# A change to a kernel

A Trainium2 kernel in raw Bass. Each change is traced through the code before it is run; then its result is given, and at the end why.

## The inputs

From the reference program:

~~~python
kernel_name = 'mk_seq_preln_d2_jaxref_r8_110f9f'
~~~

The reference program's inputs, by name, type and shape:

~~~text
L0_attn_hidden_states: float32 [2, 512, 512]
L0_attn_wq: float32 [4096, 512]
L0_attn_wk: float32 [1024, 512]
L0_attn_wv: float32 [1024, 512]
L0_attn_wo: float32 [512, 4096]
L0_ffn_gate_t: int32 [1792, 512]
L0_ffn_up_t: int32 [1792, 512]
L0_ffn_down_t: int32 [512, 1792]
L0_ffn_gate_s: float32 [1792]
L0_ffn_up_s: float32 [1792]
L0_ffn_down_s: float32 [512]
L1_attn_w_qkv: float32 [1536, 512]
L1_attn_b_qkv: float32 [1536]
L1_attn_w_out: float32 [512, 512]
L1_attn_b_out: float32 [512]
L1_ffn_A: float32 [64, 16, 512]
L1_ffn_B: float32 [64, 512, 16]
L1_ffn_Wr: float32 [64, 512]
~~~

## The kernel

This version passes the check below. Parts that the changes do not touch are left out, as marked.

~~~python
from contextlib import ExitStack
import numpy as np
import concourse.bass as bass
from concourse import mybir
P = 128
F32 = mybir.dt.float32
F32R = mybir.dt.float32r
I32 = mybir.dt.int32
ALU = mybir.AluOpType
ACT = mybir.ActivationFunctionType
BATCH, SEQ, D = 2, 512, 512
TOK = BATCH * SEQ
NT = TOK // P
DC = D // P
QT = SEQ // P
HEADS0, KV0, HD0 = 32, 8, 128
PER_KV = HEADS0 // KV0
# ... lines 18 to 29 left out
        self.dram, self.x, self.ident = dram, x, ident
        self.xT_hi, self.xT_lo = xT_hi, xT_lo
        self.ident_in, self.ln_loaded, self.ln_semaphores = ident_in, ln_loaded, ln_semaphores
        self.stats, self.moments = stats, moments
def wait(engine, semaphore, value):
    if isinstance(value, int) and value <= 0:
        return
    engine.wait_ge(semaphore, value)
def product(nc, out, left, right, start, stop):
    nc.tensor.matmul(out, left[0], right[0], start=start, stop=False)
    nc.tensor.matmul(out, left[0], right[1], start=False, stop=False)
    return nc.tensor.matmul(out, left[1], right[0], start=False, stop=stop)
LN_SEMAPHORES = ("stats_done", "moments_done", "var_done", "root_done", "inverse_done", "normal_done",
                 "turned_done", "hi_done", "lo_done")
def take_moments(nc, dve, m, number, t):
    stats_done, moments_done = m.ln_semaphores[:2]
    nc.vector.bn_stats(m.stats[:, t, :], m.x[:, t, :]).then_inc(stats_done, 1)
    dve.wait_ge(stats_done, number * NT + t + 1)
    nc.vector.bn_aggr(m.moments[:, t, :], m.stats[:, t, :]).then_inc(moments_done, 1)
class LayerNorm:
    def __init__(self, nc, m, ctx, number, parts_before, parts, normal, turned, load=None):
# ... lines 51 to 53 left out
        self.shifted, self.deviation, self.inverse = (
            ctx.enter_context(nc.sbuf_tensor(f"ln{number}_{what}", [P, NT], F32)) for what in ("shifted", "deviation", "inverse"))
# ... lines 56 to 70 left out
        at = self.columns(part)
        nc.vector.tensor_scalar(self.shifted[:, at], self.moments[:, at, 1], EPS, None, ALU.add).then_inc(var_done, 1)
    def invert(self, dve, part):
        nc, m, count = self.nc, self.m, self.parts_before + part + 1
        _, _, _, root_done, inverse_done, _, _, _, _ = m.ln_semaphores
        at = self.columns(part)
# ... lines 77 to 107 left out
        at = self.columns(part)
# ... lines 109 to 140 left out
SIDE = {0: "keys", 1: "values", 2: "out", 3: "out", 4: "keys", 5: "values", 6: "out", 7: "out"}
PIECES = [("wk", 0, 1), ("wq", 0, 2), ("wv", 0, 2), ("wq", 1, 3), ("wo", 0, 4), ("wo", 1, 4), ("wo", 2, 5),
# ... lines 143 to 148 left out
OUTPUTS = [x for s in range(GROUP) for x in
           ([(s, "out", 0), (s, "out", 1)] if SIDE[s] == "out" else []) + [(s, "attend", 0)]]
def attention0_phase(nc, m, ctx, block, base, ffn):
    dram = m.dram
    def at(what, shape, offset, dt=F32):
# ... lines 154 to 156 left out
    def sem(what):
        return ctx.enter_context(nc.semaphore(f"a0_{what}"))
    by_cos, by_sin, rotated = (at(what, [P, SEQ], 2048 * w) for w, what in enumerate(("by_cos", "by_sin", "rotated")))
    cos_q, sin_q, cos_k, sin_k = (at(what, [P, SEQ], 6144 + 2048 * w) for w, what in enumerate(("cos_q", "sin_q", "cos_k", "sin_k")))
    values_turned = at("values_turned", [P, SEQ], 14336)
    attended = pair("attended", [P, BATCH, PER_KV, SEQ], 2 * CHUNK, 16384)
    wo = pair("wo", [P, PER_KV, D], 6 * CHUNK, 8192)
    keys = pair("keys", [P, BATCH, SEQ], 8 * CHUNK, 4096)
    values = pair("values", [P, BATCH, QT, HD0], 9 * CHUNK, 4096)
    probsT = pair("probsT", [P, 2, SEQ], 10 * CHUNK, 4096)
    probs = at("probs", [P, 2, SCORE_AT[QT]], 11 * CHUNK)
    wk = pair("wk", [P, DC, HD0], 11 * CHUNK + 10240, 2048)
    wv = pair("wv", [P, DC, HD0], 11 * CHUNK + 14336, 2048)
    small = 11 * CHUNK + 18432
    query = pair("query", [P, 4, SEQ], GATE_AT, 8192)
# ... lines 172 to 174 left out
    wq = pair("wq", [P, PER_KV, DC, HD0], RAW_AT, 8192)
# ... lines 176 to 180 left out
    piece_hi, piece_split = sem("piece_hi"), sem("piece_split")
# ... lines 182 to 189 left out
    attend_made, attended_hi, attended_split = sem("attend_made"), sem("attended_hi"), sem("attended_split")
# ... lines 191 to 203 left out
    def piece_count(g, what, which):
        names = [x[:2] for x in PIECES]
        return len(FIRST_PIECES) + len(PIECES) * g + names.index((what, which)) + 1
# ... lines 207 to 211 left out
        if what in ("keys", "values"):
# ... lines 213 to 223 left out
        at = PROJECTIONS.index((s, what)) - 2
        gb = g if at >= 0 else g - 1
        sb_, before = PROJECTIONS[at]
# ... lines 227 to 233 left out
        at = OUTPUTS.index((s, what, half)) - 2
# ... lines 235 to 251 left out
    def _(sp):
# ... lines 253 to 257 left out
        for c, (what, which) in enumerate(FIRST_PIECES):
# ... lines 259 to 268 left out
        def group(g, last):
            for c, (what, which, _) in enumerate(PIECES):
# ... lines 271 to 273 left out
                done = len([x for x in PIECES[:c] if x[0] == "wo"]) if last else c
# ... lines 275 to 284 left out
    def _(pool):
# ... lines 286 to 325 left out
        for c, (what, which) in enumerate(FIRST_PIECES[:SLOTS]):
# ... lines 327 to 335 left out
        def group(g, last):
            for s in range(GROUP):
# ... lines 338 to 341 left out
                for c, (what, which, step) in enumerate(PIECES):
# ... lines 343 to 347 left out
                    if last:
                        done = len([x for x in PIECES[:c] if x[0] == "wo"])
                        before = (2 if slot == 0 else 1) + len(
                            [x for x in range(c) if (len(FIRST_PIECES) + x) % SLOTS == slot and PIECES[x][0] == "wo"])
                    else:
                        done = c
# ... lines 354 to 364 left out
    def _(pe):
# ... lines 366 to 369 left out
        def make_query(g, s, chunks):
            u = (s + 3) % GROUP
            b, j = u // PER_KV, u % PER_KV
            bank = projection_bank(g, s, "query")
# ... lines 374 to 390 left out
        def make_keys(g, s):
            b = 1 if s < 4 else 0
            bank = projection_bank(g, s, "keys")
# ... lines 394 to 399 left out
        def make_values(g, s):
            b = 1 if s < 4 else 0
            bank = projection_bank(g, s, "values")
# ... lines 403 to 411 left out
                last = nc.tensor.transpose(ps_proj[:, projection_bank(g, s, "values"), t * P:(t + 1) * P],
                                           values_turned[:, t * P:(t + 1) * P], m.ident[:])
            last.then_inc(values_placed, 1)
        def score(g, s, place):
# ... lines 416 to 420 left out
            if place == 0:
                wait(pe, rotation_split, query_rotation(gu, u))
                if u == 0:
                    wait(pe, rotation_split, rotation(gu - 1, 4, "keys"))
                elif u == PER_KV:
                    wait(pe, rotation_split, rotation(gu, 0, "keys"))
# ... lines 427 to 429 left out
            product(nc, ps_score[:, place % 2, 0:P * (i + 1)], q, k, True, True).then_inc(score_made, 1)
# ... lines 431 to 439 left out
        def attend(g, u, t):
            n = GROUP * g + u
            b = u // PER_KV
            bank = OUTPUTS.index((u, "attend", 0)) % 2
# ... lines 444 to 451 left out
        def make_out(g, s, half):
            b = 1 if s < 4 else 0
            t = 2 * (s % 2) + half
            bank = OUTPUTS.index((s, "out", half)) % 2
            gw = g - 1 if b else g
            wait_output_bank(pe, g, s, "out", half)
            if half == 0 and s in (2, 6):
                wait(pe, attended_split, GROUP * gw + PER_KV * (b + 1))
            for j in range(PER_KV):
                if half == 0 and s in (2, 6):
                    wait(pe, piece_split, weights_ready("wo", j, gw))
                at = slice(t * P, (t + 1) * P)
                last = product(nc, ps_out[:, bank, :], (attended[0][:, b, j, at], attended[1][:, b, j, at]),
                               (wo[0][:, j, :], wo[1][:, j, :]), j == 0, j == PER_KV - 1)
            last.then_inc(out_made, 1)
        def step(g, s):
            n = GROUP * g + s
            if present(g, s, "score"):
                score(g, s, 0)
                score(g, s, 1)
            if present(g, s, "attend"):
                turn(n, s, 0)
                turn(n, s, 1)
            if present(g, s, SIDE[s]):
                if SIDE[s] == "out":
                    make_out(g, s, 0)
                    make_out(g, s, 1)
                elif SIDE[s] == "keys":
                    make_keys(g, s)
                else:
                    make_values(g, s)
            if present(g, s, "score"):
                score(g, s, 2)
                score(g, s, 3)
            if present(g, s, "query"):
                make_query(g, s, [0, 1])
            if SIDE[s] == "values" and present(g, s, "values"):
                place_values(g, s)
            if present(g, s, "attend"):
                attend(g, s, 0)
                turn(n, s, 2)
                attend(g, s, 1)
                turn(n, s, 3)
            if present(g, s, "query"):
                make_query(g, s, [2, 3])
            if present(g, s, "attend"):
                attend(g, s, 2)
                attend(g, s, 3)
# ... lines 500 to 525 left out
    def _(dve):
# ... lines 527 to 538 left out
        def mask(g, s, place):
# ... lines 540 to 555 left out
            nc.vector.tensor_tensor_reduce(
                out=probs[:, slot, at:at + w], in0=src, in1=causal[:, SEQ - w:SEQ], scale=-float(HD0) ** -0.5,
                scalar=-LOWEST, op0=ALU.add, op1=ALU.min, accum_out=least[:, slot, i:i + 1]).then_inc(score_masked, 1)
# ... lines 559 to 564 left out
        def rotate(g, s, what):
            bank = projection_bank(g, s, what)
# ... lines 567 to 576 left out
        def add_out(g, s, h):
            t = (1 if s < 4 else 0) * QT + 2 * (s % 2) + h
            count = out_count(g, s, h)
            dve.wait_ge(out_made, count)
            wait(dve, out_added, count - QT)
            nc.vector.tensor_tensor(m.x[:, t, :], ps_out[:, OUTPUTS.index((s, "out", h)) % 2, :],
                                    m.x[:, t, :], ALU.add).then_inc(out_added, 1)
        def split_values(g, s):
            b = 1 if s < 4 else 0
            dve.wait_ge(values_hi, values_count(g, s))
            nc.vector.tensor_tensor(values[1][:, b], ps_proj[:, projection_bank(g, s, "values"), :].rearrange(
                "p (t d) -> p t d", t=QT), values[0][:, b].bitcast(F32), ALU.subtract).then_inc(values_split, 1)
# ... lines 589 to 591 left out
        def step(g, s):
            n = GROUP * g + s
            if present(g, s, "score"):
                mask(g, s, 0)
                mask(g, s, 1)
            if present(g, s, "attend"):
                split_turned(g, s, 0)
                split_turned(g, s, 1)
            side = SIDE[s] if present(g, s, SIDE[s]) else None
            if side == "out":
                add_out(g, s, 0)
                add_out(g, s, 1)
            if present(g, s, "score"):
                mask(g, s, 2)
                mask(g, s, 3)
            if side == "keys":
                rotate(g, s, "keys")
            if present(g, s, "attend"):
                split_turned(g, s, 2)
            if present(g, s, "score"):
                invert(g, s)
            if present(g, s, "attend"):
                split_turned(g, s, 3)
            if side == "values":
                split_values(g, s)
            if present(g, s, "query"):
                rotate(g, s, "query")
            if present(g, s, "attend"):
                b, j = s // PER_KV, s % PER_KV
                dve.wait_ge(attended_hi, n + 1)
                nc.vector.tensor_tensor(attended[1][:, b, j, :], ps_out[:, OUTPUTS.index((s, "attend", 0)) % 2, :],
                                        attended[0][:, b, j, :].bitcast(F32), ALU.subtract).then_inc(attended_split, 1)
# ... lines 624 to 673 left out
    def _(act):
# ... lines 675 to 701 left out
        def turn_values(g, s):
            act.wait_ge(values_made, values_count(g, s))
            nc.scalar.copy(values_turned[:], ps_proj[:, projection_bank(g, s, "values"), :]).then_inc(values_copied, 1)
# ... lines 705 to 710 left out
        def step(g, s):
            n = GROUP * g + s
            if present(g, s, "attend"):
                round_turned(g, s, 0)
                round_turned(g, s, 1)
            if present(g, s, "score"):
                exponent(g, s, 0)
                exponent(g, s, 1)
            side = SIDE[s] if present(g, s, SIDE[s]) else None
            if side == "values":
                turn_values(g, s)
            if present(*step_before(g, s), "query"):
                round_rotated(*step_before(g, s), "query")
            if present(g, s, "score"):
                exponent(g, s, 2)
                exponent(g, s, 3)
            if present(g, s, "attend"):
                round_turned(g, s, 2)
                round_turned(g, s, 3)
            if side == "values":
                round_values(g, s)
            if present(g, s, "score"):
                slot = (s + 1) % 2
                act.wait_ge(total_inverted, n + 2)
                for i in range(QT):
                    tile = probs[:, slot, SCORE_AT[i]:SCORE_AT[i + 1]]
                    nc.scalar.activation(tile, tile, ACT.Copy, scale=inverse[:, slot, i:i + 1]).then_inc(probs_ready, 1)
            if side == "keys":
                round_rotated(g, s, "keys")
            if present(g, s, "attend"):
                b, j = s // PER_KV, s % PER_KV
                act.wait_ge(attend_made, 4 * n + 4)
                wait(act, out_made, NT * g if b else NT * g - PER_KV)
                nc.scalar.copy(attended[0][:, b, j, :],
                               ps_out[:, OUTPUTS.index((s, "attend", 0)) % 2, :]).then_inc(attended_hi, 1)
# ... lines 746 to 768 left out
class Ffn0:
    def __init__(self, nc, m, ctx, base):
        self.nc, self.m = nc, m
        def at(what, shape, offset, dt=F32):
            return nc.alloc_sbuf_tensor_at(f"f0_{what}", shape, dt, offset=base + offset)
        def sem(what):
            return ctx.enter_context(nc.semaphore(f"f0_{what}"))
# ... lines 776 to 786 left out
        self.ps_gate = ctx.enter_context(nc.psum_tensor("ps_gate", [P, 2, 512], F32))
        self.ps_up = ctx.enter_context(nc.psum_tensor("ps_up", [P, 2, 512], F32))
        self.ps_out = ctx.enter_context(nc.psum_tensor("ps_out", [P, QT, 512], F32))
# ... lines 790 to 793 left out
        self.made, self.silu_done, self.hidden_made = sem("made"), sem("silu_done"), sem("hidden_made")
# ... lines 795 to 817 left out
    def split_hi(self, act, f, k, use):
        for w, hi in enumerate((self.gate[0][:, k], self.up[0][:, k], self.down[0][:, f, :])):
            act.wait_ge(self.raw_in[k][w], 16 * use)
            if w == 0:
                wait(act, self.made, 2 * f - 2)
# ... lines 823 to 828 left out
    def scalar(self, act):
        nc = self.nc
        def chunk(f, k, use, last=False):
            if not last:
                self.split_hi(act, f + 1, 1 - k, use + k)
            for b in range(BATCH):
                q = 2 * f + b
                act.wait_ge(self.columns_copied, f + 1)
                act.wait_ge(self.made, q + 1)
# ... lines 838 to 874 left out
        def chunk(f, k, last=False):
# ... lines 876 to 896 left out
    def add_out(self, dve, t):
# ... lines 898 to 901 left out
        nc.vector.tensor_tensor(m.x[:, t, :], m.x[:, t, :], self.hidden[:, t % 2, :], ALU.add).then_inc(self.out_added, 1)
        dve.wait_ge(self.out_added, t + 1)
        take_moments(nc, dve, m, 2, t)
    def tensor(self, pe, bank_read, reads):
        nc, m, gate, up, down, hidden0 = self.nc, self.m, self.gate, self.up, self.down, self.hidden0
        def make(f, k, b):
# ... lines 908 to 918 left out
            last.then_inc(self.made, 1)
# ... lines 920 to 943 left out
    def second_sequence(self, pe, t, chunks):
        nc, down, hidden1 = self.nc, self.down, self.hidden1
        at = slice((t - QT) * P, (t - QT + 1) * P)
        for f in chunks:
            mm = product(nc, self.out_bank(t), (hidden1[0][:, f, at], hidden1[1][:, f, at]),
# ... lines 949 to 951 left out
            elif t == NT - 1:
                mm.then_inc(self.chunk_free, 1)
CHUNK = 4 * D * 4
GATE_AT = FC * CHUNK
RAW_AT = GATE_AT + 16384
# ... lines 957 to 962 left out
HPC = P // HD1
CHUNKS1 = HEADS1 // HPC
STEPS1 = 2 * HPC
UNITS1 = CHUNKS1 * STEPS1
PAIRS = HPC // 2
# ... lines 968 to 974 stand in the diff
        return nc.alloc_sbuf_tensor_at(f"a1_{what}", shape, dt, offset=base + offset)
    def pair(what, shape, offset, size):
        return at(f"{what}_hi", shape, offset, F32R), at(f"{what}_lo", shape, offset + size, F32R)
    def sem(what):
        return ctx.enter_context(nc.semaphore(f"a1_{what}"))
    stacked_q = at("stacked_q", [P, BATCH, PAIRS, 2, SEQ], 0, F32R)
    stacked_k = at("stacked_k", [P, BATCH, PAIRS, SEQ], 4 * CHUNK, F32R)
    values = at("values", [P, BATCH, QT, HPC, 2, HD1], 6 * CHUNK, F32R)
    values_turned = at("values_turned", [P, SEQ], 7 * CHUNK)
    out_bias = at("out_bias", [P, D], 7 * CHUNK + 2048)
    attended = pair("attended", [P, SEQ], 7 * CHUNK + 4096, 2048)
    probs = at("probs", [P, 4, SCORE_AT[QT]], 8 * CHUNK)
    probsT = pair("probsT", [P, 2, SCORE_AT[QT]], 8 * CHUNK + 20480, 10240)
    wq, wk, wv = (pair(what, [P, DC, P], GATE_AT + 4096 * w, 2048) for w, what in enumerate(("wq", "wk", "wv")))
    wo = pair("wo", [P, D], GATE_AT + 12288, 2048)
# ... lines 990 to 993 left out
    query, keys = pair("query", [P, SEQ], HIDDEN0_AT, 2048), pair("keys", [P, SEQ], HIDDEN0_AT + 4096, 2048)
# ... lines 995 to 997 left out
    bias = at("bias", [P, 3, CHUNKS1], SMALL_AT + 192)
# ... lines 999 to 1002 left out
    ps_score, ps_turn, ps_side = ffn.ps_gate, ffn.ps_out, ffn.ps_out[:, 3, :]
    ps_attend = ffn.ps_up[:, 0, :]
    ps_back = ffn.ps_up[:, 1, :].rearrange("p (t n) -> p t n", t=QT)
    raw_in = [sem(f"{w}_in") for w in ("wq", "wk", "wv", "wo")]
    query_out, keys_out, stacked_q_in, stacked_k_in = sem("query_out"), sem("keys_out"), sem("stacked_q_in"), sem("stacked_k_in")
    bias_in, causal_in, out_bias_in = sem("bias_in"), sem("causal_in"), sem("out_bias_in")
    pick_in, zeros_set, stack_zero = [sem(f"pick_in{b}") for b in range(BATCH)], sem("zeros_set"), sem("stack_zero")
    wait_passed, wait_passed_sp = sem("wait_passed"), sem("wait_passed_sp")
# ... lines 1011 to 1016 stand in the diff
    total_inverted, attend_summed, result_made = sem("total_inverted"), sem("attend_summed"), sem("result_made")
# ... lines 1018 to 1048 stand in the diff
        at = ("wq", "wk", "wv").index(what)
        return at + 1 if isinstance(c, int) and c == 0 else 3 + 4 * (c - 1) + at + 1
    def unit(c, s, ahead):
        c, u = (c, s + ahead) if s + ahead < STEPS1 else (c + 1, s + ahead - STEPS1)
        return (c, u) if not isinstance(c, int) or 0 <= c < CHUNKS1 else None
    def result_period(c, s):
        return 2 * c - 1 + s // 8 if s % 8 == 1 and (not isinstance(c, int) or (1 <= c if s < 8 else 0 <= c < CHUNKS1)) else None
    def each_chunk(engine, step):
        step(-1, STEPS1 - 2)
        step(-1, STEPS1 - 1)
        for s in range(STEPS1):
            step(0, s)
        with engine.Fori(1, CHUNKS1 - 1) as c:
            for s in range(STEPS1):
                step(c, s)
        for s in range(STEPS1):
            step(CHUNKS1 - 1, s)
        for s in range(8):
            step(CHUNKS1, s)
    DMAS_Q, DMAS_K = 6, 4
    spill_q = nc.dram_tensor("a1_spill_q", (BATCH, 2, P, SEQ), F32).ap()
    spill_k = nc.dram_tensor("a1_spill_k", (BATCH, 2, P, SEQ), F32).ap()
# ... lines 1071 to 1073 left out
    def read_back(pool, c, s):
        what, b = SIDE1[s % 8], batch_of(s)
        p = period(c, s)
        wait(pool, score_made, 4 * HPC * (p - 1))
        wait(pool, query_out if what == "query" else keys_out, 2 * 16 * (p + 1))
        pool.sem_inc(wait_passed_pool, 1)
        if what == "query":
            for place, part in enumerate((0, 0, 1)):
                for e in range(2):
                    rows = spill_q[b, part].rearrange("(a e d) n -> e d a n", a=PAIRS, e=2)
                    at = 32 * place + HD1 * e
                    pool.dma_start(stacked_q[at:at + HD1, b, :, e, :], rows[e]).then_inc(stacked_q_in, 16)
        else:
            for place, part in enumerate((0, 1, 0)):
                rows = spill_k[b, part].rearrange("(a r) n -> r a n", a=PAIRS)
                pool.dma_start(stacked_k[32 * place:32 * place + 32, b], rows).then_inc(stacked_k_in, 16)
            pool.dma_start(stacked_k[96:P, b].rearrange("p a n -> p (a n)"),
                             dram["slope"][c if s < 8 else c + 1]).then_inc(stacked_k_in, 16)
    @block.sync
    def _(sp):
# ... lines 1094 to 1100 left out
        def write_out(c, s):
            what, b = SIDE1[s % 8], batch_of(s)
            wait(sp, operand_split, operand_count(c, s))
            sp.sem_inc(wait_passed_sp, 1)
            if what == "query":
                wait(sp, stacked_q_in, 16 * DMAS_Q * (period(c, s) - 1))
            else:
                wait(sp, stacked_k_in, 16 * DMAS_K * (period(c, s) - 1))
            for part in range(2):
                src, dst, done = (query, spill_q, query_out) if what == "query" else (keys, spill_k, keys_out)
                sp.dma_start(dst[b, part], src[part][:].bitcast(F32)).then_inc(done, 16)
        def load(c, what, of):
            w = ("wq", "wk", "wv", "wo").index(what)
            wait(sp, piece_split, piece_count(of - 1, what))
            sp.sem_inc(wait_passed_sp, 1)
            sp.dma_start(raw[:, w, :], dram[what + "1"][of]).then_inc(raw_in[w], 16)
        def chunk(c):
            write_out(c, 0)
            if not isinstance(c, int) or c < CHUNKS1 - 1:
                for what in ("wq", "wk", "wv"):
                    load(c, what, c + 1)
# ... lines 1122 to 1134 stand in the diff
        chunk(CHUNKS1 - 1)
    @block.gpsimd
    def _(pool):
        pool.wait_ge(ffn.weights_split, 3 * FC)
        nc.gpsimd.memset(zeros[:], 0.0).then_inc(zeros_set, 1)
        pool.wait_ge(zeros_set, 1)
        def split(landed, count, what):
            w = ("wq", "wk", "wv", "wo").index(what)
            pair_ = (wq, wk, wv, wo)[w]
            src, zero = raw[:, w, :], zeros[:]
            if what != "wo":
                src, zero = (x.rearrange("p (c n) -> p c n", c=DC) for x in (src, zero))
            pool.wait_ge(raw_in[w], 16 * landed)
            nc.gpsimd.tensor_tensor(pair_[0][:], src, zero, ALU.add).then_inc(piece_hi, 1)
            pool.wait_ge(piece_hi, count)
            nc.gpsimd.tensor_tensor(pair_[1][:], src, pair_[0][:].bitcast(F32), ALU.subtract).then_inc(piece_split, 1)
        def add_out_bias():
            pool.wait_ge(out_bias_in, 16)
            pool.wait_ge(m.ln_semaphores[LN_SEMAPHORES.index("normal_done")], 3 * NT)
            for t in range(NT):
                nc.gpsimd.tensor_tensor(m.x[:, t, :], m.x[:, t, :], out_bias[:], ALU.add).then_inc(bias_added, 1)
        def chunk(c):
            more = not isinstance(c, int) or c < CHUNKS1 - 1
            first = isinstance(c, int) and c == 0
            if first:
# ... lines 1160 to 1177 stand in the diff
            pool.dma_start(stacked_q[96:P, b].rearrange("p a e n -> p (a e n)"),
                           dram["pick"][:, b * 2 * PAIRS * SEQ:(b + 1) * 2 * PAIRS * SEQ]).then_inc(pick_in[b], 16)
            nc.gpsimd.memset(stacked_q[0:96, b].rearrange("p a e n -> p (a e n)").bitcast(F32), 0.0).then_inc(stack_zero, 1)
            pool.wait_ge(stack_zero, b + 1)
        pool.wait_ge(ffn.made, 2 * FC)
# ... lines 1183 to 1221 stand in the diff
                wait(pe, stacked_q_in, 16 * DMAS_Q * (2 * cu + b + 1))
                wait(pe, stacked_k_in, 16 * DMAS_K * (2 * cu + b + 1))
            wait(pe, score_masked, 4 * n + i - 1)
            nc.tensor.matmul(ps_score[:, i % 2, 0:P * (i + 1)], stacked_q[:, b, j // 2, j % 2, i * P:(i + 1) * P],
                             stacked_k[:, b, j // 2, 0:P * (i + 1)], start=True, stop=True).then_inc(score_made, 1)
        def turn(cu, u, t):
            n = STEPS1 * cu + u
# ... lines 1229 to 1231 left out
            for k in ((t,) if t < 2 else (2, 3)):
                for i in range(k, QT):
                    at = SCORE_AT[i] + k * P
                    to = KEY_AT[k] - TURNED_AT[t] + (i - k) * P
                    last = nc.tensor.transpose(ps_turn[:, t, to:to + P], probs[:, u % 4, at:at + P], m.ident[:])
            last.then_inc(turned, 1)
        def attend(cu, u, part):
# ... lines 1239 to 1245 stand in the diff
                last = nc.tensor.matmul(
                    ps_attend[0:2 * HD1, k * P:SEQ], values[:, b, k, j].rearrange("p h d -> p (h d)"),
                    probsT[part][:, u % 2, KEY_AT[k]:KEY_AT[k] + SEQ - k * P],
# ... lines 1249 to 1257 stand in the diff
                wait(pe, result_made, four)
            for t in range(QT):
                last = nc.tensor.transpose(ps_back[:, t], gathered[:, t * P:(t + 1) * P], m.ident[:])
            last.then_inc(gathered_turned, 1)
        def turn_result(p):
            wait(pe, result_made, 2 * p + 2)
            for t in range(QT):
                last = nc.tensor.transpose(ps_back[:, t], result[:, t].rearrange("p j d -> p (j d)"), m.ident[:])
            last.then_inc(result_turned, 1)
        half = FC // 2
        ffn.tensor(pe, bank_read, reads)
        ffn.second_sequence(pe, 4, range(FC))
        ffn.second_sequence(pe, 5, range(half))
# ... lines 1271 to 1283 stand in the diff
                turn(*turning, 0)
                turn(*turning, 1)
            if scoring:
                score(*scoring, 0)
                score(*scoring, 1)
            if turning:
                turn(*turning, 2)
            if attending:
                attend(*attending, 0)
            if scoring:
                score(*scoring, 2)
                score(*scoring, 3)
# ... lines 1296 to 1312 stand in the diff
    @block.vector
    def _(dve):
        ffn.vector(dve)
        for t in range(QT):
# ... lines 1317 to 1327 left out
        def add_bias(c, s):
            what = side(c, s)
            of = c + 1 if what == "query" or s >= 8 else c
            add = bias[:, 0 if what == "query" else 1, bass.ds(of, 1)]
            dve.wait_ge(side_made, side_count(c, s))
            wait(dve, operand_split, operand_count(c, s) - 2)
            if what == "query":
                nc.vector.tensor_scalar(biased_q[:], ps_side, add, None, ALU.add).then_inc(side_read, 1)
            else:
                nc.vector.tensor_scalar(biased_k[:], ps_side, add, None, ALU.add).then_inc(side_read, 1)
# ... lines 1338 to 1352 left out
        def split_turned(cu, u, t):
            at = slice(TURNED_AT[t], TURNED_AT[t] + TURNED_WIDTH[t])
            dve.wait_ge(turned_hi, 3 * (STEPS1 * cu + u) + t + 1)
            nc.vector.tensor_tensor(probsT[1][:, u % 2, at], ps_turn[:, t, 0:TURNED_WIDTH[t]],
                                    probsT[0][:, u % 2, at].bitcast(F32), ALU.subtract).then_inc(turned_split, 1)
        def divide(cu, u):
            half, count = u // 4 % 2, 4 * cu + u // 4 + 1
            wait(dve, gathered_turned, count)
            nc.vector.reciprocal(inverse[:], total[:, half]).then_inc(total_inverted, 1)
            nc.vector.tensor_reduce(summed[:].rearrange("p i j d -> p (i j) d"),
                                    ps_back.rearrange("p i (j h d) -> p (i j) d h", j=4, h=2),
                                    mybir.AxisListType.X, ALU.add).then_inc(attend_summed, 1)
            dve.wait_ge(total_inverted, count)
            dve.wait_ge(attend_summed, count)
            nc.vector.tensor_tensor(result[:, :, 4 * half:4 * half + 4, :], summed[:],
                                    inverse[:].unsqueeze(3).to_broadcast((P, QT, 4, HD1)), ALU.mult).then_inc(result_made, 1)
        def step(c, s):
            scoring, turning = unit(c, s, 3), unit(c, s, 1)
            c1, s1, side1 = earlier(c, s, 1)
            c2, s2, side2 = earlier(c, s, 2)
            last_steps = isinstance(c, int) and c == CHUNKS1
            if s == 5 and unit(c, s, 0):
                wait(dve, attended_split, 2 * c)
                nc.vector.tensor_copy(value_bias[:], bias[:, 2, bass.ds(c, 1)]).then_inc(value_bias_set, 1)
            if s % 4 == 1 and unit(c2, s2, 0):
# ... lines 1378 to 1395 stand in the diff
            if at_once and side1 in ("query", "keys"):
                split_operand(c1, s1)
            if not at_once and side2 in ("query", "keys"):
                split_operand(c2, s2)
            if scoring:
                mask(*scoring, 0)
                mask(*scoring, 1)
            if turning:
                split_turned(*turning, 0)
                split_turned(*turning, 1)
            if side1 == "spread":
                b = batch_of(s1)
                dve.wait_ge(values_hi, period(c1, s1) + 1)
                heads = values[:, b].rearrange("p t j h d -> p (t j) h d")
                nc.vector.tensor_tensor(heads[:, :, 1, :], ps_side.rearrange("p (n d) -> p n d", d=HD1),
                                        heads[:, :, 0, :].bitcast(F32), ALU.subtract).then_inc(side_read, 1)
            if result_period(c1, s1) is not None:
                p = result_period(c1, s1)
                dve.wait_ge(value_bias_set, c1 + 1 if s1 >= 8 else c1)
                dve.wait_ge(attended_hi, p + 1)
                nc.vector.scalar_tensor_tensor(attended[1][:], ps_back.rearrange("p t n -> p (t n)"), value_bias[:],
                                               attended[0][:].bitcast(F32), ALU.add, ALU.subtract).then_inc(attended_split, 1)
            if scoring:
                mask(*scoring, 2)
# ... lines 1420 to 1426 stand in the diff
        norm.shift(dve, 1)
        dve.wait_ge(causal_in, 16)
        step(-1, 13)
# ... lines 1430 to 1436 stand in the diff
        each_chunk(dve, step)
    @block.scalar
    def _(act):
# ... lines 1440 to 1442 left out
        def exponent(cu, u, i):
            n = STEPS1 * cu + u
            tile = probs[:, u % 4, SCORE_AT[i]:SCORE_AT[i + 1]]
            if i == 0 and u % 4 == 0:
                wait(act, total_inverted, 4 * cu + u // 4 - 1)
# ... lines 1448 to 1450 left out
        def round_turned(cu, u, t):
            n = STEPS1 * cu + u
            at = slice(TURNED_AT[t], TURNED_AT[t] + TURNED_WIDTH[t])
# ... lines 1454 to 1457 left out
        def gather(cu, u):
# ... lines 1459 to 1461 left out
            act.wait_ge(attend_made, STEPS1 * cu + u + 1)
            nc.scalar.copy(gathered[rows], ps_attend[0:2 * HD1]).then_inc(attend_read, 1)
        def round_operand(c, s):
            what = side(c, s)
            src, hi = (biased_q, query[0]) if what == "query" else (biased_k, keys[0])
            wait(act, query_out if what == "query" else keys_out, 2 * 16 * period(c, s))
            act.wait_ge(side_read, side_count(c, s))
            nc.scalar.copy(hi[:], src[:]).then_inc(operand_hi, 1)
        def step(c, s):
            masked, turning = unit(c, s, 2), unit(c, s, 1)
            c1, s1, side1 = earlier(c, s, 1)
            if masked:
                exponent(*masked, 0)
                exponent(*masked, 1)
            if turning:
                for t in range(3):
                    round_turned(*turning, t)
            if side1 == "values":
                act.wait_ge(side_made, side_count(c1, s1))
                nc.scalar.copy(values_turned[:], ps_side).then_inc(side_read, 1)
            elif side1 == "spread":
                act.wait_ge(side_made, side_count(c1, s1))
                heads = values[:, batch_of(s1)].rearrange("p t j h d -> p (t j) h d")
                nc.scalar.copy(heads[:, :, 0, :], ps_side.rearrange("p (n d) -> p n d", d=HD1)).then_inc(values_hi, 1)
            if result_period(c1, s1) is not None:
                act.wait_ge(value_bias_set, c1 + 1 if s1 >= 8 else c1)
                act.wait_ge(result_turned, result_period(c1, s1) + 1)
                nc.scalar.activation(attended[0][:], ps_back.rearrange("p t n -> p (t n)"), ACT.Identity,
                                     bias=value_bias[:]).then_inc(attended_hi, 1)
            if masked:
                exponent(*masked, 2)
                exponent(*masked, 3)
            if unit(c, s, 0):
# ... lines 1495 to 1505 stand in the diff
    dram = m.dram
    with ExitStack() as ctx:
        def sb(what, shape, dt=F32):
            return ctx.enter_context(nc.sbuf_tensor(f"moe_{what}", shape, dt))
        def pair(what, shape):
            return sb(f"{what}_hi", shape, F32R), sb(f"{what}_lo", shape, F32R)
        def sem(what):
            return ctx.enter_context(nc.semaphore(f"moe_{what}"))
        KC = KR // P
        down_raw = sb("down_raw", [P, DC, KR])
        up_raw = sb("up_raw", [P, KC, D])
        router_raw = sb("router_raw", [P, DC, EXPERTS])
        zeros = sb("zeros", [P, D])
        down, up, router = pair("down", [P, DC, KR]), pair("up", [P, KC, D]), pair("router", [P, DC, EXPERTS])
# ... lines 1520 to 1531 left out
        ps_score = ctx.enter_context(nc.psum_tensor("moe_ps_score", [P, 512], F32))
        ps_rank = ctx.enter_context(nc.psum_tensor("moe_ps_rank", [P, 2, 2, 512], F32))
        ps_turn = ctx.enter_context(nc.psum_tensor("moe_ps_turn", [P, 2, 512], F32))
        ps_out = ctx.enter_context(nc.psum_tensor("moe_ps_out", [P, 512], F32))
        router_in, down_in, up_in = sem("router_in"), [sem(f"down_in{i}") for i in range(DC)], [sem(f"up_in{i}") for i in range(2)]
# ... lines 1537 to 1548 left out
        def _(pool):
            nc.gpsimd.memset(zeros[:], 0.0).then_inc(zeros_set, 1)
            pool.wait_ge(zeros_set, 1)
            for k in range(KC):
                if k % 4 == 0:
                    pool.wait_ge(up_in[k // 4], 16)
                nc.gpsimd.tensor_tensor(up[0][:, k, :], up_raw[:, k, :], zeros[:], ALU.add).then_inc(up_hi, 1)
# ... lines 1556 to 1558 left out
        def _(sp):
# ... lines 1560 to 1567 left out
            sp.wait_ge(stored, 16 * NT)
        @block.tensor
        def _(pe):
# ... lines 1571 to 1603 left out
            def make_out(t):
                if t >= 1:
                    pe.wait_ge(added, t)
                for k in range(KC):
                    if k % 4 == 0:
                        pe.wait_ge(turned_split, 2 * t + k // 4 + 1)
                        if t == 0:
                            pe.wait_ge(up_split, k + 4)
                    last = product(nc, ps_out[:], [x[:, t % 2, k, :] for x in ranksT], [x[:, k, :] for x in up], k == 0, k == KC - 1)
                last.then_inc(out_made, 1)
# ... lines 1614 to 1623 left out
        def _(dve):
# ... lines 1625 to 1628 left out
            def pick(t):
# ... lines 1630 to 1645 left out
                nc.vector.tensor_tensor_reduce(out=gated[:, k, :], in0=expd[:, k, :], in1=chosen[:, k, :], scale=1.0, scalar=0.0,
                                               op0=ALU.mult, op1=ALU.add, accum_out=total[:, k:k + 1]).then_inc(gates_made, 1)
# ... lines 1648 to 1668 left out
            for t in range(NT):
# ... lines 1670 to 1680 left out
                nc.vector.tensor_tensor(m.x[:, t, :], ps_out[:], m.x[:, t, :], ALU.add).then_inc(added, 1)
# ... lines 1682 to 1710 left out
def program(nc, dram, out):
    with ExitStack() as ctx:
        def sb(what, shape, dt=F32):
            return ctx.enter_context(nc.sbuf_tensor(what, shape, dt))
        m = Model(dram=dram, x=sb("x", [P, NT, D]), ident=sb("ident", [P, P]),
                  xT_hi=sb("xT_hi", [P, DC, TOK], F32R), xT_lo=sb("xT_lo", [P, DC, TOK], F32R),
                  ident_in=ctx.enter_context(nc.semaphore("ident_in")),
                  ln_loaded=[ctx.enter_context(nc.semaphore(f"ln_loaded{t}")) for t in range(NT)],
                  ln_semaphores=[ctx.enter_context(nc.semaphore(f"ln_{what}")) for what in LN_SEMAPHORES],
                  stats=sb("stats", [P, NT, 6]), moments=sb("moments", [P, NT, 2]))
        with ExitStack() as layers:
            base = nc.sbuf_base
            base += -base % 32
            layers.enter_context(nc.sbuf_tensor("arena", [P, (ARENA + 32) // 4], F32))
# ... lines 1725 to 1791 left out
~~~

## The check

Each version is built for the chip and then run in the instruction-level simulator with its race detector on. The run must end, and the outputs must be finite and agree with the reference within bounds. A version can fail by a data race, a semaphore race, a deadlock, NaN or inf, wrong values, a read of memory that it has not written, or a refusal by the build. The simulator fills memory that was never written with NaN and refuses most reads of bytes that still belong to an earlier tile.

## Change 1, to the kernel above

~~~diff
--- before.py
+++ after.py
@@ -968,7 +968,8 @@
 TURNED_AT = [0, SEQ, 2 * SEQ - P]
 TURNED_WIDTH = [SEQ, SEQ - P, SEQ - P]
 KEY_AT = [0, SEQ, 2 * SEQ - P, 3 * SEQ - 3 * P]
-SIDE1 = {0: "keys", 1: "values", 2: "spread", 3: "out", 4: "out", 5: "out", 6: "out", 7: "query"}
+SIDE1 = {0: "keys", 2: "values", 3: "spread", 4: "out", 6: "query"}
+BACK1 = (3, 5, 6)
 def ffn0_attention1_phase(nc, m, ctx, block, base, ffn, bank_read, reads):
     dram = m.dram
     def at(what, shape, offset, dt=F32):
@@ -1011,6 +1012,7 @@
     wait_passed_pool = sem("wait_passed_pool")
     piece_hi, piece_split = sem("piece_hi"), sem("piece_split")
     side_made, side_read = sem("side_made"), sem("side_read")
+    back_made, back_read = sem("back_made"), sem("back_read")
     operand_hi, operand_split, values_hi = sem("operand_hi"), sem("operand_split"), sem("values_hi")
     score_made, score_masked, exp_done = sem("score_made"), sem("score_masked"), sem("exp_done")
     turned, turned_hi, turned_split, attend_made = sem("turned"), sem("turned_hi"), sem("turned_split"), sem("attend_made")
@@ -1018,31 +1020,46 @@
     value_bias_set, attended_hi, bias_added = sem("value_bias_set"), sem("attended_hi"), sem("bias_added")
     attend_read, gathered_turned = sem("attend_read"), sem("gathered_turned")
     result_turned, attended_split = sem("result_turned"), sem("attended_split")
+    def out_there(c, s):
+        return not isinstance(c, int) or (1 <= c if s < 8 else 0 <= c < CHUNKS1)
     def side(c, s):
-        what = SIDE1[s % 8]
+        what = SIDE1.get(s % 8)
         if not isinstance(c, int):
             return what
         if what == "out":
-            there = 1 <= c if s < 8 else 0 <= c < CHUNKS1
+            there = out_there(c, s)
         elif what == "query" or s >= 8:
             there = c < CHUNKS1 - 1
         else:
             there = 0 <= c < CHUNKS1
         return what if there else None
+    def back(c, s):
+        return s % 8 in BACK1 and out_there(c, s)
+    def steps_until(c, s):
+        steps = [(-1, k) for k in range(6, STEPS1)] + [(d, k) for d in range(CHUNKS1 + 1) for k in range(8 if d == CHUNKS1 else STEPS1)]
+        return [x for x in steps if x <= (c, s)]
     def side_count(c, s):
         if not isinstance(c, int):
-            return STEPS1 * c + s + 2
-        steps = [(-1, k) for k in range(7, STEPS1)] + [(d, k) for d in range(CHUNKS1 + 1) for k in range(8 if d == CHUNKS1 else STEPS1)]
-        return len([x for x in steps if side(*x) and x <= (c, s)])
+            return 10 * (c - 1) + side_count(1, s)
+        return len([x for x in steps_until(c, s) if side(*x)])
+    def back_count(c, s):
+        if not isinstance(c, int):
+            return 6 * (c - 1) + back_count(1, s)
+        return len([x for x in steps_until(c, s) if back(*x)])
+    def half_made(c, s):
+        c, s = (c, s + 1) if s + 1 < STEPS1 else (c + 1, 0)
+        if isinstance(c, int) and c < 0:
+            return None
+        return (c, s) if side(c, s) in ("keys", "values", "query") else None
     def earlier(c, s, steps):
         c, s = (c, s - steps) if s >= steps else (c - 1, s - steps + STEPS1)
         return c, s, side(c, s)
     def period(c, s):
-        return 2 * c + {"keys": 1, "values": 1, "spread": 1, "query": 2, "out": -1}[SIDE1[s % 8]] + s // 8
+        return 2 * c + {"keys": 1, "values": 1, "spread": 1, "query": 2, "out": -1}[SIDE1.get(s % 8, "out")] + s // 8
     def batch_of(s):
-        return (1 if SIDE1[s % 8] != "query" else 0) ^ s // 8
+        return (1 if SIDE1.get(s % 8) != "query" else 0) ^ s // 8
     def operand_count(c, s):
-        return 3 + 4 * c + {0: 1, 7: 2, 8: 3, 15: 4}[s]
+        return 3 + 4 * c + {0: 1, 6: 2, 8: 3, 14: 4}[s]
     def piece_count(c, what):
         if what == "wo":
             return 3 + 4 * c + (1 if isinstance(c, int) and c == CHUNKS1 - 1 else 4)
@@ -1122,13 +1139,13 @@
             if not isinstance(c, int) or c > 0:
                 load(c, "wo", c)
             if not isinstance(c, int) or c < CHUNKS1 - 1:
-                for s in (7, 8, 15):
+                for s in (6, 8, 14):
                     write_out(c, s)
-        write_out(-1, 7)
+        write_out(-1, 6)
         write_out(-1, 8)
         sp.wait_ge(ffn.chunk_free, 8)
         sp.dma_start(out_bias[:], dram["out_bias"].to_broadcast((P, D))).then_inc(out_bias_in, 16)
-        write_out(-1, 15)
+        write_out(-1, 14)
         chunk(0)
         with sp.Fori(1, CHUNKS1 - 1) as c:
             chunk(c)
@@ -1160,18 +1177,18 @@
                 read_back(pool, c, 0)
                 add_out_bias()
             if more:
-                wait(pool, side_made, side_count(c - 1, 15))
+                wait(pool, side_made, side_count(c - 1, 14))
                 split(c + 2, piece_count(c + 1, "wq"), "wq")
             if not first:
                 read_back(pool, c, 0)
             if more:
-                for what, s in (("wk", 0), ("wv", 1)):
+                for what, s in (("wk", 0), ("wv", 2)):
                     wait(pool, side_made, side_count(c, s))
                     split(c + 2, piece_count(c + 1, what), what)
-            wait(pool, side_made, side_count(c, 6))
+            wait(pool, back_made, back_count(c, 6))
             split(c + 1, piece_count(c, "wo"), "wo")
             if more:
-                for s in (7, 8, 15):
+                for s in (6, 8, 14):
                     read_back(pool, c, s)
         def prepare(b):
             pool.wait_ge(ffn.chunk_free, 2 * b + 2)
@@ -1183,39 +1200,47 @@
         for what in ("wq", "wk", "wv"):
             split(1, piece_count(0, what), what)
         prepare(0)
-        read_back(pool, -1, 7)
+        read_back(pool, -1, 6)
         pool.wait_ge(ffn.chunk_free, 5)
         read_back(pool, -1, 8)
         prepare(1)
-        read_back(pool, -1, 15)
+        read_back(pool, -1, 14)
         chunk(0)
         with pool.Fori(1, CHUNKS1 - 1) as c:
             chunk(c)
         chunk(CHUNKS1 - 1)
     @block.tensor
     def _(pe):
-        def side_work(c, s):
+        def project(c, s, halves):
             what, b = side(c, s), batch_of(s)
-            if what in ("query", "keys", "values"):
-                w = {"query": wq, "keys": wk, "values": wv}[what]
+            if 0 in halves:
                 of = c + 1 if what == "query" or s >= 8 else c
                 wait(pe, piece_split, piece_count(of, {"query": "wq", "keys": "wk", "values": "wv"}[what]))
-            elif what == "out":
-                wait(pe, attended_split, period(c, s) + 1)
-                wait(pe, piece_split, piece_count(c if s >= 8 else c - 1, "wo"))
+                wait(pe, side_read, side_count(c, s) - 1)
+            w = {"query": wq, "keys": wk, "values": wv}[what]
+            at = slice(b * SEQ, (b + 1) * SEQ)
+            for k in [2 * h + e for h in halves for e in range(2)]:
+                last = product(nc, ps_side, [x[:, k, :] for x in w], (m.xT_hi[:, k, at], m.xT_lo[:, k, at]), k == 0, k == DC - 1)
+            if 1 in halves:
+                last.then_inc(side_made, 1)
+        def spread(c, s):
             wait(pe, side_read, side_count(c, s) - 1)
-            at = slice(b * SEQ, (b + 1) * SEQ)
-            if what in ("query", "keys", "values"):
-                for k in range(DC):
-                    last = product(nc, ps_side, [x[:, k, :] for x in w],
-                                   (m.xT_hi[:, k, at], m.xT_lo[:, k, at]), k == 0, k == DC - 1)
-            elif what == "spread":
-                for t in range(QT):
-                    last = nc.tensor.transpose(ps_side[:, t * P:(t + 1) * P], values_turned[:, t * P:(t + 1) * P], m.ident[:])
+            for t in range(QT):
+                last = nc.tensor.transpose(ps_side[:, t * P:(t + 1) * P], values_turned[:, t * P:(t + 1) * P], m.ident[:])
+            last.then_inc(side_made, 1)
+        def make_out(c, s):
+            t = s % 8 - 3
+            wait(pe, attended_split, period(c, s) + 1)
+            wait(pe, piece_split, piece_count(c if s >= 8 else c - 1, "wo"))
+            if back(c, s):
+                wait(pe, back_read, back_count(c, s) - 1)
+                if s % 8 == 5 and unit(c, s - 2, 0):
+                    wait(pe, attend_summed, 4 * c + 2 * (s // 8) + 1)
+                bank, done = ffn.ps_up[:, 1, :], back_made
             else:
-                t = s % 8 - 3
-                last = product(nc, ps_side, [x[:, t * P:(t + 1) * P] for x in attended], [x[:] for x in wo], True, True)
-            last.then_inc(side_made, 1)
+                wait(pe, side_read, side_count(c, s) - 1)
+                bank, done = ps_side, side_made
+            product(nc, bank, [x[:, t * P:(t + 1) * P] for x in attended], [x[:] for x in wo], True, True).then_inc(done, 1)
         def score(cu, u, i):
             n, b, j = STEPS1 * cu + u, u // HPC, u % HPC
             if i == 0 and j == 0:
@@ -1239,7 +1264,7 @@
             n, b, j = STEPS1 * cu + u, u // HPC, u % HPC
             if part == 0:
                 if j == 0:
-                    wait(pe, side_read, side_count(cu, 2) if b else side_count(cu - 1, 10))
+                    wait(pe, side_read, side_count(cu, 3) if b else side_count(cu - 1, 11))
                 wait(pe, attend_read, n)
                 wait(pe, turned_split, 3 * n + 3)
             for k in range(QT):
@@ -1249,9 +1274,10 @@
                     start=part == 0 and k == 0, stop=part == 1 and k == QT - 1)
             if part == 1:
                 last.then_inc(attend_made, 1)
-        def turn_gathered(cu, u):
+        def turn_gathered(cu, u, c, s):
             four = 4 * cu + u // 4
             wait(pe, attend_read, STEPS1 * cu + u + 1)
+            wait(pe, back_read, back_count(c, s))
             if u // 4 % 2 == 0:
                 wait(pe, attended_split, 2 * cu + u // HPC)
             else:
@@ -1271,13 +1297,13 @@
         norm.turn(pe, 0)
         ffn.second_sequence(pe, 5, range(half, FC))
         norm.ready(pe, 0)
-        side_work(-1, 7)
+        project(-1, 6, [0, 1])
         ffn.second_sequence(pe, 6, range(half))
-        side_work(-1, 8)
+        project(-1, 8, [0, 1])
         ffn.second_sequence(pe, 7, range(half))
         ffn.second_sequence(pe, 6, range(half, FC))
         ffn.second_sequence(pe, 7, range(half, FC))
-        side_work(-1, 9)
+        project(-1, 10, [0, 1])
         def step(c, s):
             scoring, turning, attending = unit(c, s, 3), unit(c, s, 1), unit(c, s, 0)
             if turning:
@@ -1296,17 +1322,23 @@
             if attending:
                 attend(*attending, 1)
             if s % 4 == 0 and unit(*earlier(c, s, 1)[:2], 0):
-                turn_gathered(*earlier(c, s, 1)[:2])
+                turn_gathered(*earlier(c, s, 1)[:2], c, s)
             if result_period(c, s) is not None:
                 turn_result(result_period(c, s))
             if isinstance(c, int) and (c, s) == (-1, STEPS1 - 2):
                 norm.ready(pe, 1)
-            if side(c, s):
-                side_work(c, s)
+            if s % 8 in (3, 4, 5, 6) and out_there(c, s):
+                make_out(c, s)
+            if side(c, s) in ("keys", "values", "query"):
+                project(c, s, [0, 1] if isinstance(c, int) and c < 0 else [1])
+            elif side(c, s) == "spread":
+                spread(c, s)
+            if half_made(c, s):
+                project(*half_made(c, s), [0])
         pe.wait_ge(pick_in[0], 16)
         pe.wait_ge(ffn.out_scaled, 6)
         step(-1, 13)
-        side_work(-1, 10)
+        spread(-1, 11)
         norm.turn(pe, 1)
         pe.wait_ge(pick_in[1], 16)
         each_chunk(pe, step)
@@ -1378,18 +1410,23 @@
                 divide(c2, s2)
             if side1 in ("query", "keys"):
                 add_bias(c1, s1)
-            elif side1 == "out":
+            elif s1 % 8 in (3, 4, 5, 6) and out_there(c1, s1):
                 t = QT * batch_of(s1) + s1 % 8 - 3
-                dve.wait_ge(side_made, side_count(c1, s1))
+                if back(c1, s1):
+                    bank, made, read, count = ffn.ps_up[:, 1, :], back_made, back_read, back_count(c1, s1)
+                else:
+                    bank, made, read, count = ps_side, side_made, side_read, side_count(c1, s1)
+                dve.wait_ge(made, count)
                 if isinstance(c1, int) and c1 == 0 and s1 == 11:
                     dve.wait_ge(bias_added, NT)
-                wait(dve, side_read, side_count(c1, s1) - 1)
-                nc.vector.tensor_tensor(m.x[:, t, :], ps_side, m.x[:, t, :], ALU.add).then_inc(side_read, 1)
+                wait(dve, read, count - 1)
+                nc.vector.tensor_tensor(m.x[:, t, :], bank, m.x[:, t, :], ALU.add).then_inc(read, 1)
                 if last_steps:
-                    dve.wait_ge(side_read, side_count(c1, s1))
+                    dve.wait_ge(read, count)
                     take_moments(nc, dve, m, 3, t)
             elif last_steps and s == 0:
-                dve.wait_ge(side_read, side_count(CHUNKS1 - 1, 14))
+                dve.wait_ge(side_read, side_count(CHUNKS1 - 1, 12))
+                dve.wait_ge(back_read, back_count(CHUNKS1 - 1, 14))
                 for t in range(QT):
                     take_moments(nc, dve, m, 3, t)
             at_once = isinstance(c, int) and c < 0
@@ -1420,7 +1457,7 @@
                 mask(*scoring, 3)
             if turning:
                 split_turned(*turning, 2)
-        step(-1, 8)
+        step(-1, 7)
         step(-1, 9)
         ffn.add_out(dve, 6)
         ffn.add_out(dve, 7)
@@ -1430,7 +1467,7 @@
         norm.invert(dve, 1)
         for t in range(QT, NT):
             norm.normalise(dve, t)
-        step(-1, 11)
+        step(-1, 12)
         for t in range(QT, NT):
             norm.split(dve, t)
         norm.normal_free(dve, 1)
@@ -1495,11 +1532,11 @@
                 gather(c, s)
             if side1 in ("query", "keys"):
                 round_operand(c1, s1)
-        step(-1, 8)
+        step(-1, 7)
         step(-1, 9)
         norm.root(act, 1)
-        step(-1, 10)
         step(-1, 11)
+        step(-1, 12)
         norm.round(act, 1)
         each_chunk(act, step)
 def moe_phase(nc, m, out):
~~~

### Trace

1. Hunks in order.
- `SIDE1` is remapped: keys 0, values 2, spread 3, out 4, query 6. `BACK1 = (3, 5, 6)` is new.
- New semaphores `back_made`, `back_read`.
- New helpers `out_there`, `back`, `steps_until`, `back_count`, `half_made`. `side`, `side_count`, `period`, `batch_of` and `operand_count` are changed.
- SP: `write_out` steps become 6, 8, 14.
- Pool: waits use steps 14, 2, 6; the "wo" split waits on `back_made`; `read_back` steps change.
- PE: `side_work` is split into `project` (two halves), `spread` and `make_out`. Out products for steps 3, 5, 6 go to `ffn.ps_up[:, 1, :]`, the bank of `ps_back`.
- PE: `attend` waits on spread steps 3 and 11; `turn_gathered` gains a `back_read` wait; the prologue and step tail change.
- DVE: the residual add picks the bank and semaphore; last-step waits and prologue steps change.
- ACT: prologue steps change.

2. Side counts, run by hand. The steps with a side, from (-1,6): (-1,6)=1, (-1,8)=2, (-1,10)=3, (-1,11)=4, (-1,14)=5, (0,0)=6, (0,2)=7, (0,3)=8, (0,6)=9, (0,8)=10, (0,10)=11, (0,11)=12, (0,12)=13, (0,14)=14, (1,0)=15. Chunk 1 then has steps 0, 2, 3, 4, 6, 8, 10, 11, 12, 14, which is ten, so the symbolic form `10 * (c - 1) + side_count(1, s)` agrees. Back steps in a middle chunk are 3, 5, 6, 11, 13, 14, which is six, agreeing with `6 * (c - 1)`.

3. Operand counts. (-1,6): 3-4+2=1; (-1,8): 2; (-1,14): 3; (0,0): 4; (0,6): 5. The sequence rises by one for each operand, in the order SP writes them. The numbering is sound.

4. Prologue. PE issues `project(-1, 6, [0, 1])`, `project(-1, 8, ...)`, `project(-1, 10, ...)`, `step(-1, 13)`, `spread(-1, 11)`. DVE steps 7, 9, 13, 12 read sides 6, 8, none, 11. ACT steps 7, 9, 11, 12 read 6, 8, 10, 11. Each `side_made` count has a reader one step later. `half_made(-1,13)` returns None because its c is negative, and step (-1,14) projects both halves. At (-1,15) half 0 of (0,0) starts after `side_read` reaches 5, which the DVE add for (-1,14) supplies. The prologue advances.

5. Question: does anything write `ps_side` between the two halves of a projection? Half 0 comes at the end of steps 15, 1, 5, 7, 9, 13; half 1 comes in the next step. In steps 6 and 14 `make_out` precedes half 1, but `back` is true there, so its bank is `ps_up[:, 1, :]`. `ps_turn` is indexed by t in 0..2, while `ps_side` is index 3. The Trainium skill's PSUM page says a first matmul's flag clears bits over its own bank only, so the open sum in `ps_side` survives. `start` is `k == 0` only, so half 1 adds to it. That suspicion ends on those lines.

6. `values` reuse. Spread (c,3) fills `values[:, 1]` at step 4, and `attend` of units 8..15 waits on `side_count(cu, 3)`. Earlier attends of that batch precede the new spread in PE order, and PE matmuls complete in program order. ACT writes only after the spread's `side_made`. Ordered.

7. Now `make_out`: `wait(pe, attended_split, period(c, s) + 1)`. Question: does `period` still yield the out period for steps 3, 4, 5, 6? It looks up `SIDE1.get(s % 8, "out")`.
- s%8 = 4: "out", -1.
- s%8 = 5: absent from `SIDE1`, so the default "out", -1.
- s%8 = 3: `SIDE1` has "spread", so +1.
- s%8 = 6: `SIDE1` has "query", so +2.

So steps 3 and 6 share their number with another kind of work, and `period` answers for that other kind.

8. Values at the first out step. `out_there(0, s)` is true for s >= 8, so the first is (0,11). period(0,11) = 0 + 1 + 1 = 2, and PE waits for `attended_split` >= 3. The out period would be -1 + 1 = 0, a wait for 1.

9. Who increments `attended_split`? Only the DVE `scalar_tensor_tensor` under `result_period(c1, s1) is not None`, once per result. It waits `attended_hi >= p + 1`; ACT makes that after `result_turned >= p + 1`; PE makes that in `turn_result(p)`. Results exist at s%8 == 1: (0,1) gives None since c >= 1 is required there; (0,9) gives p = 0; (1,1) gives p = 1; (1,9) gives p = 2. By PE step (0,11) only `turn_result(0)` has been issued, so `attended_split` can reach 1 at most. The third increment needs `turn_result(2)` at PE step (1,9), behind the stuck wait on the same in-order PE stream. The cycle is PE waits on DVE, DVE on ACT, ACT on PE. No schedule avoids it.

10. Does an earlier line fail first? In chunk 0 before (0,11) the back bank takes only `turn_gathered` at (0,4) and (0,8) and `turn_result(0)` at (0,9). `back_count` is 0 at both gathered steps, so those new waits are skipped, and no back product has yet been written. The new operands are fp32 PSUM outputs of matmuls and one PSUM input to a DVE add, legal by the PSUM page. No earlier fault shows in the printed lines.

11. Remaining places. Step 14 has the same defect: period(0,14) = 3, a wait for 4. In DVE, `t = QT * batch_of(s1) + s1 % 8 - 3` with s1 = 6 calls `batch_of`, which sees "query" and returns 0, so t = 3 in place of 7; s1 = 14 gives 7 in place of 3. Results of those two token tiles would be swapped: wrong values, but never reached. `batch_of` for step 3 sees "spread" and returns 1, as out needs.

12. Back bank ordering. `make_out(c,5)` also waits on `attend_summed` 4c+1 or 4c+3, the divide after the gather at step 4 or 12, and `turn_gathered` waits on `back_read`. Any remaining question there comes after the stuck wait.

13. Weighing. The wait of step 8 is certain and comes first: PE should stop at chunk 0, step 11, wanting `attended_split` 3 when 1 is the most it can reach. The swapped tiles of step 11 lie behind it. The forecast is a deadlock.

Verdict before the run: it deadlocks (chance of passing: 2 in 100).

### Result

The version failed with a data race.

~~~text
RaceCondition: Single-core race (core 0)
WRITE(a1_query_lo_5121) without proper synchronization with prior op READ(a1_query_lo_5121) that updates a1_query_out to 64, but this WRITE only waited on a1_query_out >= 32. The prior op is SDMA packets on HWDGE queue of SP (qSPDynamicHW) engines 0,1,2,3,4,5,6,7,8,9,10,11,12,13,14,15 (#152 on engine 0).
Prior Instruction I-5198 :  SP DMACopy out=[dt.float32@a1_spill_q_set+196608:[[512, 128], [1, 512]]] in=[dt.float32@a1_query_lo_5121_set:[[512, 128], [1, 512]]] queue=qSPDynamicHW mode=Copy oob_is_err=True cce_op=AluOpType.bypass single_packet=False ant_dge_precooked=True  update:S[a1_query_out]+=16
Current Instruction I-9049 : DVE TensorTensor wait:S[a1_operand_hi]>=3 out=[dt.float32r@a1_query_lo_5121_set:[[512, 128], [1, 512]]] in=[dt.float32@a1_biased_q_5118_set:[[512, 128], [1, 512]], dt.float32@a1_query_hi_5120_set:[[512, 128], [1, 512]]] op=AluOpType.subtract  update:S[a1_operand_split]++1
  Fil
~~~

## Trying a fix

The read is part 1 of `write_out(-1, 14)`, taking `query_out` to 64. The DVE write waits `operand_hi` 3, the same operand: it is split twice. At (-1,15) `at_once` splits `side1`; at (0,0) `side2` is again (-1,14). The 32 is that operand's `round_operand` wait. Moving the query from 15 to 14 in `SIDE1` exposed this; the extra `operand_split` also corrupts later counts. One split is needed: leaving it to (0,0) matches every later chunk. Shared steps are mishandled elsewhere too: `period` gives 3 and 6 the wrong wait (trace steps 7 to 9), `batch_of` swaps tiles (step 11), and `if side1 in ("query", "keys")` with its `elif` skips the residual add at `s1` 6 and 14, so `back_read` falls short.

~~~diff
--- before.py
+++ after.py
@@ -1231,5 +1231,5 @@
         def make_out(c, s):
             t = s % 8 - 3
-            wait(pe, attended_split, period(c, s) + 1)
+            wait(pe, attended_split, 2 * c + s // 8)
             wait(pe, piece_split, piece_count(c if s >= 8 else c - 1, "wo"))
             if back(c, s):
@@ -1411,6 +1411,6 @@
             if side1 in ("query", "keys"):
                 add_bias(c1, s1)
-            elif s1 % 8 in (3, 4, 5, 6) and out_there(c1, s1):
-                t = QT * batch_of(s1) + s1 % 8 - 3
+            if s1 % 8 in (3, 4, 5, 6) and out_there(c1, s1):
+                t = QT * (1 - s1 // 8) + s1 % 8 - 3
                 if back(c1, s1):
                     bank, made, read, count = ffn.ps_up[:, 1, :], back_made, back_read, back_count(c1, s1)
@@ -1430,5 +1430,5 @@
                 for t in range(QT):
                     take_moments(nc, dve, m, 3, t)
-            at_once = isinstance(c, int) and c < 0
+            at_once = isinstance(c, int) and c < 0 and s < STEPS1 - 1
             if at_once and side1 in ("query", "keys"):
                 split_operand(c1, s1)
~~~

Operand 3 is now split only at (0,0), before its `write_out` can pass `operand_split` 3. The out wait becomes 1 at (0,11) and 2 at (1,3), counts already reachable. Every back product gets a DVE add, so `back_read` rises six per middle chunk. The risk is the bank shared with `ps_back`, now actually exercised; its gather, divide, result and out uses recount in order. Left-out lines keep some doubt. Chance of passing: 85 in 100.

The patched version passed the check.

The run confirms the four edits together, none alone; it was not on a chip. The double split is cured. The prologue no longer splits this operand at (-1, 15), and SP's spill of it waits for the split at (0, 0). "`batch_of` swaps tiles" holds, in the failing version, only where the query is absent, as at (`CHUNKS1 - 1`, 14); elsewhere the add is skipped. `period` and `batch_of` still answer for the side work at shared steps, but no printed line of the out work asks them now.

## Why change 1 failed

The deciding rule comes from the code: each operand is split once, whichever look-back reaches it. Before the change the query stood at step 15, so (-1, 15) had no query one step behind it, step (0, 0) had it one step behind but with `at_once` false and nothing to split two steps behind, and only step (0, 1) split it.

A chip is exposed too (not run). The repeat likely writes equal bytes, but its extra `a1_operand_split` increment makes 4, which meets `operand_count(0, 0)`, so SP may spill keys before they are split.

The trace in hindsight. Step 3's numbers are right, and the patched version keeps `operand_count`, but the step checked only the counts waited for and never counted the splits that raise `a1_operand_split`. Step 4 counted readers one step later and never ran the `at_once` and `side2` lines across the border from (-1, 15) to (0, 0). Those lines were printed. Step 10's "No earlier fault" falls with them.

Steps 7 to 9 are sound, but that hang lies behind the race (not run), so step 13's "comes first" is false.

Step 11 is partly false. While a query exists at step 6 or 14, the `elif` add is skipped, so `back_read` would stall and no tile is swapped. The swapped tile arises only where the query is absent, as in chunk `CHUNKS1 - 1`. The patched version separates the branches and uses `1 - s1 // 8`.

To carry over. When a change moves pipelined work to another step, run each special-case flag over the steps either side of the prologue border and count how often each item is handled; a flag on the current step can handle an item twice through two look-back distances.
